# A change to a kernel

A Trainium2 kernel in raw Bass. Each change is traced through the code before it is run; then its result is given, and at the end why.

## The inputs

The reference program's inputs, by name, type and shape:

~~~text
x: float32 [32, 64, 512]
ctx_4096: float32 [32, 64, 512]
mask_BxSxS2_ff0: float32 [32, 64, 64]
g_xattn: float32 [1]
g_ffn: float32 [1]
L0_xattn_wq: float32 [512, 4096]
L0_xattn_wk: float32 [512, 1024]
L0_xattn_wv: float32 [512, 1024]
L0_xattn_wo: float32 [4096, 512]
L0_ffn_route_w: float32 [8, 512]
L0_ffn_A: float32 [8, 16, 512]
L0_ffn_Bw: float32 [8, 512, 16]
~~~

## The kernel

This version passes the check below. Parts that the changes do not touch are left out, as marked.

~~~python
from contextlib import ExitStack
import numpy as np
import concourse.bass as bass
from concourse import mybir
from concourse.alu_op_type import AluOpType as ALU
F32 = mybir.dt.float32
F32R = mybir.dt.float32r
ACT = mybir.ActivationFunctionType
AX = mybir.AxisListType
P = 128
BATCH, SEQ, DM = 32, 64, 512
HEADS, KV_HEADS, DH = 32, 8, 128
# ... lines 13 to 15 left out
KT = DM // P
GROUP = HEADS // KV_HEADS
HALVES, CHUNKS, SUBS = 2, 2, 2
ALL_CHUNKS = HALVES * CHUNKS
CHUNK = BATCH * SEQ // ALL_CHUNKS
CHUNK_TILES = CHUNK // P
HALF_TILES = CHUNKS * CHUNK_TILES
TILES = HALVES * HALF_TILES
CHUNK_SEQS = CHUNK // SEQ
SUB_SEQS = CHUNK_SEQS // SUBS
PAIRS = SUB_SEQS // 2
HEAD_PAIRS = GROUP // 2
ER = EXPERTS * RANK
ROUTED = EXPERTS + ER
GROUPS = HALVES * KV_HEADS
UNITS = GROUPS * CHUNKS
STEPS = UNITS * SUBS
HALF_STEPS = STEPS // 2
WIDE = STEPS - 4
ROWS = HEAD_PAIRS * SUB_SEQS
# ... lines 36 to 42 stand in the diff
COS, SIN, IDENT, RANKS = 0, SEQ, 2 * SEQ, 2 * SEQ + P
TABLE = RANKS + EXPERTS
V_PARTS = [(ch, tt) for ch in range(2) for tt in range(CHUNK_TILES)]
def keys_of(i):
    return [("k", i, h) for h in range(KV_HEADS)]
def values_of(i):
    return [("v", i, part) for part in range(len(V_PARTS))]
JOBS = [*keys_of(0), *values_of(0), *keys_of(1), *values_of(1), *values_of(2), *values_of(3), *keys_of(3), *keys_of(2)]
JOB_NO = {job: n for n, job in enumerate(JOBS)}
K_NO = {job: n for n, job in enumerate(j for j in JOBS if j[0] == "k")}
V_NO = {job: n for n, job in enumerate(j for j in JOBS if j[0] == "v")}
K_JOBS = len(K_NO)
VALUES_MADE = JOB_NO[values_of(3)[-1]] + 1
KEYS_3_MADE = JOB_NO[keys_of(3)[-1]] + 1
FIRST = [("wk", 0)] + [("ctx", 0, kt) for kt in range(KT)] + [("wk", 1)]
BEFORE_JOBS = len(FIRST)
SPLITS_BESIDE = {n: [("wk", n + 2)] for n in range(KV_HEADS - 2)}
for _kt in range(KT):
    SPLITS_BESIDE.setdefault(3 + _kt, []).append(("wv", _kt, 0))
    SPLITS_BESIDE.setdefault(7 + _kt, []).append(("wv", _kt, 1))
    SPLITS_BESIDE.setdefault(8 + _kt, []).append(("ctx", 1, _kt))
    SPLITS_BESIDE[22 + _kt] = [("ctx", 2, _kt)]
    SPLITS_BESIDE[33 + _kt] = [("ctx", 3, _kt)]
    SPLITS_BESIDE[57 + _kt] = [("wo", _kt)]
FIRST += [w for n in sorted(SPLITS_BESIDE) for w in SPLITS_BESIDE[n] if w[0] != "wo"]
NEAR = len(FIRST) - 2 * KT
AT_ONCE = BEFORE_JOBS + 3
FETCH_BESIDE = {}
for _n in sorted(SPLITS_BESIDE):
    for _w in SPLITS_BESIDE[_n]:
        if _w in FIRST[AT_ONCE:]:
            FETCH_BESIDE.setdefault(max(_n - 4, 0) if _n < 20 else _n - 8, []).append(_w)
X_PAIRS = [[("x", half, tt, c) for c in range(CHUNKS)] for half in range(HALVES) for tt in range(CHUNK_TILES)]
X_BESIDE = {8: 4, 11: 5, 13: 6, 16: 7, 32: 0, 35: 1, 38: 2, 41: 3}
X_COMBINE, X_TURN, X_PLACES = 1, 4, 3
X_ORDER = list(X_BESIDE.values())
X_NO = {pair: n for n, pair in enumerate(X_ORDER)}
X_FETCH = [6, 8, 9] + [n + X_TURN + 1 for n in list(X_BESIDE)[:-X_PLACES]]
RING = [("wo", n) for n in range(HEADS)]
RING_NO = {w: n for n, w in enumerate(RING)}
FIRST_NO = {w: n for n, w in enumerate(FIRST)}
SPLIT_NO = {w: n for n, w in enumerate(w for w in FIRST + RING)}
def low_on_vector(w):
    if w[0] == "wo":
        return w[1] < GROUP or w[1] % GROUP == 3
    return w[0] in ("ctx", "wk") or (w[0] == "wv" and w[2] == 1 and w[1] >= 2)
LOW_NO = {}
for _v in (True, False):
    LOW_NO.update({w: n for n, w in enumerate(w for w in FIRST + RING if low_on_vector(w) == _v)})
# ... lines 92 to 94 left out
PIECE_OF = {A: i for i, (first, n) in enumerate(PIECES) for A in range(first, first + n)}
# ... lines 96 to 114 left out
def sums_of(k):
    early, middle, late = products_of(k)
    done = [i for b, i in early]
    after = [i for b, i in late]
    b = (early or [(0, 0)])[0][0]
    return ([(b, j) for j, s in enumerate(SUMS) if s[1] in done], [(b, j) for j, s in enumerate(SUMS) if s[1] in after])
def ropes_of(k):
    early, late = sums_of(k)
    pending = sums_of(k - 1)[1] if k else [(1, 3)]
    pending = [q for q in pending if q[1] == 3]
    rest = [q for q in late if q[1] != 3]
    if len(early) == 2:
        return early[:1], early[1:], rest
    return pending, early, rest
Q_AFTER = {50: [(0, 0), (0, 1)], 51: [(0, 2)], 52: [(0, 3)], 53: [(0, 4), (0, 5)], 55: [(0, 6)],
# ... lines 130 to 135 stand in the diff
_blocks = []
for _G in range(GROUPS):
    for _hp in range(HEAD_PAIRS):
        if _G and _hp == 1:
            _free += [(Q_SLOT[_G - 1, h, 0], (_G - 1, 0)) for h in range(HEAD_PAIRS)]
        for _c in range(CHUNKS):
            _s, _user = _free.pop(0)
# ... lines 143 to 147 left out
for _n, _job in enumerate(JOBS):
# ... lines 149 to 153 left out
ROPE_NO = {rope: n for n, rope in enumerate(ROPES)}
# ... lines 155 to 157 left out
for _e in range(0, HALF_TILES, 2):
    _k = 30 + _e // 2
    place(_k, 3, "turn", _e)
    place(_k, 3, "turn", _e + 1)
    place(_k, 4, "route", _e)
    place(_k, 4, "route", _e + 1)
    place(_k, 6, "turn weighted", _e)
    place(_k, 6, "turn weighted", _e + 1)
# ... lines 166 to 172 left out
NORMS = [x for n in sorted(X_BESIDE) for x in X_PAIRS[X_BESIDE[n]]]
NORMS += [("expert", t) for t in range(TILES)]
NORM_NO = {norm: n for n, norm in enumerate(NORMS)}
def wo_late(k):
    G, r = divmod(k, 4)
    lot = [[GROUP * G + 2, GROUP * G + 3] if G else [], [GROUP * G + 4], [GROUP * G + 5], []][r]
    return [n for n in lot if n < HEADS] if G < KV_HEADS else []
def build(nc, x, ctx_T, mask, g_attn, g_ffn, wq, wk, wv, wo, routed_w, lora_b, table, out):
# ... lines 181 to 185 left out
    v_kept = nc.dram_tensor("v_kept", (ALL_CHUNKS, KV_HEADS, 2, P, CHUNK_TILES, DH), F32, kind="Internal").ap()
    wq_kept = nc.dram_tensor("wq_kept", (HEAD_PAIRS_ALL, P, BLOCKS, 2, 2, DH), F32, kind="Internal").ap()
    xB_kept = nc.dram_tensor("xB_kept", (BLOCKS, P, 2, 2, CHUNK), F32, kind="Internal").ap()
    wo_kept = nc.dram_tensor("wo_kept", (HEADS, P, 2, DM), F32, kind="Internal").ap()
    with ExitStack() as stack:
        def bank(name):
            return stack.enter_context(nc.psum_tensor(name, [P, 512], F32))
        def sem(name):
            return stack.enter_context(nc.semaphore(name))
        def sb_at(offset, name, shape, dt=F32):
            return nc.alloc_sbuf_tensor_at(name, shape, dt, offset=offset)
        xB = sb_at(2048, "xB", [P, BLOCKS, 2, 2, CHUNK], F32R)
        near_raw = sb_at(2048, "near_raw", [P, NEAR, 512])
        base = 2048 + 57344
        wv_s = sb_at(base, "wv_s", [P, 2, KT, KV_HEADS * DH], F32R)
        ctxT = [sb_at(base + 32768 + 16384 * i, f"ctxT{i}", [P, 2, KT, CHUNK], F32R) for i in range(2)]
        wk_s = sb_at(base + 65536, "wk_s", [P, KV_HEADS, 2, KT, DH], F32R)
        vst = sb_at(base + 98304, "vst", [P, VST, 2, 512], F32R)
        kst = sb_at(base + 114688, "kst", [P, KST, CHUNK])
        wq_s = sb_at(base, "wq_s", [P, 2, BLOCKS, 2, 2, DH], F32R)
        k_r = sb_at(base + 28672, "k_r", [P, 2, CHUNK])
        acc = sb_at(base + 32768, "acc", [P, HALF_TILES, DM])
        wo_s = [sb_at(base + place, f"wo_s{i}", [P, 2, DM], F32R)
                for i, place in enumerate((49152, 53248, 57344, 61440, 86016, 114688))]
# ... lines 210 to 231 stand in the diff
        tab = sb("tab", [P, TABLE])
        routedT = sb("routedT", [P, KT, ROUTED])
        lora_bT = sb("lora_bT", [P, DM])
        gates = sb("gates", [P, 2])
        gates_t = sb("gates_t", [P, 2])
        stats = sb("stats", [P, 4, 6])
        moments = sb("moments", [P, 4, 2])
        var_eps = sb("var_eps", [P, 4])
        rstd = sb("rstd", [P, 4])
        power = sb("power", [P, 1])
        neg_max = sb("neg_max", [P, 2, ROWS])
        row_sum = sb("row_sum", [P, 2, ROWS])
        row_inv = sb("row_inv", [P, 2, ROWS])
        top = sb("top", [P, 2, 2 + 2 * EXPERTS])
        assert cursor[0] <= 229344
        proj = [bank(f"proj{i}") for i in range(3)]
        small, score, turned = bank("small"), bank("score"), bank("turned")
        attn = [bank("attn0"), bank("attn1")]
        kv_banks = [score, turned] + attn
        table_in, gates_in, routed_in = sem("table_in"), sem("gates_in"), sem("routed_in")
        mask_in = [sem(f"mask_in{c}") for c in range(CHUNKS)]
        acc_in = [sem(f"acc_in{t}") for t in range(HALF_TILES)]
        x_in = [sem(f"x_in{i}") for i in range(X_PLACES)]
        first_in = [sem(f"first_in{i}") for i in range(len(FIRST))]
        xB_moved = [sem(f"xB_moved{i}") for i in range(BLOCKS)]
        raw_in = [sem(f"raw_in{i}") for i in range(RAW)]
        wq_raw_in = [sem(f"wq_raw_in{i}") for i in range(2)]
        wq_in = [sem(f"wq_in{i}") for i in range(2)]
        wo_in = [sem(f"wo_in{i}") for i in range(WO_SLOTS)]
        k_in = [sem(f"k_in{i}") for i in range(2)]
        v_in = [sem(f"v_in{i}") for i in range(2)]
        k_stored = [sem(f"k_stored{i}") for i in range(KST)]
        v_stored = [sem(f"v_stored{i}") for i in range(VST)]
        wq_stored = [sem(f"wq_stored{i}") for i in range(2)]
        wo_stored = [sem(f"wo_stored{i}") for i in range(WO_SLOTS)]
        stored = [sem(f"stored{t}") for t in range(HALF_TILES)]
        made, x_turned, produced, scored = sem("made"), sem("x_turned"), sem("produced"), sem("scored")
        probs_turned, values_used, out_projected = sem("probs_turned"), sem("values_used"), sem("out_projected")
        x1_turned, routed, weighted_turned, mixed = sem("x1_turned"), sem("routed"), sem("weighted_turned"), sem("mixed")
        gates_ready, x_high, raw_high, wq_high = sem("gates_ready"), sem("x_high"), sem("raw_high"), sem("wq_high")
        shifted, exponentials, probs_high, v_high = sem("shifted"), sem("exponentials"), sem("probs_high"), sem("v_high")
        copied, out_high = sem("copied"), sem("out_high")
        x1_copied, weighted_copied = sem("x1_copied"), sem("weighted_copied")
        raw_low_v, x_low, q_summed = sem("raw_low_v"), sem("x_low"), sem("q_summed")
        ln_stats, ln_moments, ln_var, ln_done = sem("ln_stats"), sem("ln_moments"), sem("ln_var"), sem("ln_done")
        times_cos, rope_added, masked, max_found = sem("times_cos"), sem("rope_added"), sem("masked"), sem("max_found")
        summed, inverted, probs_low, v_low = sem("summed"), sem("inverted"), sem("probs_low"), sem("v_low")
# ... lines 279 to 284 stand in the diff
        ident = tab[:, IDENT:IDENT + P]
        def raw_place(w):
            if w in RING_NO:
                return raw[:, RING_NO[w] % RAW, :]
            n = FIRST_NO[w]
# ... lines 290 to 296 stand in the diff
            if w[0] == "x":
                return x_in[x_number(w) % X_PLACES], 16 * CHUNKS * (x_number(w) // X_PLACES + 1)
            if w in FIRST_NO:
                return first_in[FIRST_NO[w]], 16
            return raw_in[RING_NO[w] % RAW], 16 * (RING_NO[w] // RAW + 1)
        def lows_made(w):
            return (raw_low_v if low_on_vector(w) else raw_low_g), LOW_NO[w] + 1
        def raw_source(w):
# ... lines 305 to 310 left out
            if w[0] == "wo":
                return wo[w[1] * DH:(w[1] + 1) * DH, :]
            return x_tiles[w[1] * HALF_TILES + w[3] * CHUNK_TILES + w[2]]
        def raw_halves(w):
# ... lines 315 to 317 left out
            if w[0] == "wk":
                return *(wk_s[:, w[1], part] for part in range(2)), here.rearrange("p (k n) -> p k n", k=KT)
            if w[0] == "wv":
                return *(wv_s[:, part, w[1], w[2] * 512:(w[2] + 1) * 512] for part in range(2)), here
            return wo_s[w[1] % WO_SLOTS][:, 0], wo_s[w[1] % WO_SLOTS][:, 1], here
        def wq_halves(b, piece):
            first, blocks = PIECES[piece]
            here = wq_s[:, b % 2, first:first + blocks]
            if piece == 0:
                src = wq_raw[:, b % 2, :, 0:DH].rearrange("p (b k) n -> p b k n", b=2)
            elif piece == 1:
                src = wq_raw[:, b % 2, 2:4, DH:2 * DH].unsqueeze(1)
            else:
                src = combined[:, first - S2:first - S2 + 2]
            return here[:, :, 0], here[:, :, 1], src
# ... lines 333 to 338 left out
        def expert_place(t):
            return late_s[:, t % 2, :] if t >= HALF_TILES and t % 4 >= 2 else expert_s[:, t % 2, :]
        def expert_banks(t):
            if t >= HALF_TILES:
                work = (score, turned) if t >= TILES - 2 else (small, proj[2])
                return proj[t % 2], work[t % 2]
            return (turned, score)[t % 2], (small, score)[t % 2]
        def by_seq(ap):
            return ap.rearrange("p (b s) -> p b s", s=SEQ)
        def rotated(r):
            return rot[:, r % 2, :]
        def chunk_of(u):
            G, c = divmod(u, CHUNKS)
            return G, c, (G // KV_HEADS) * CHUNKS + c
        def x_split(pair):
            tt = pair % CHUNK_TILES
            cols = slice(tt * P, (tt + 1) * P)
            for i, b in enumerate(proj):
                yield b[:, :].rearrange("p (b k t) -> p b k t", b=2, k=2), [
                    xB[:, 2 * i:2 * i + 2, part, :, cols] for part in range(2)]
            yield small[:, 0:2 * P].rearrange("p (b k t) -> p b k t", b=1, k=2), [
                xB[:, 6:7, part, :, cols] for part in range(2)]
        block = stack.enter_context(nc.Block())
        @block.sync
        def _(e):
            def fetch_raw(n):
                w = RING[n]
                if n >= RAW:
                    e.wait_ge(*lows_made(RING[n - RAW]))
                else:
                    e.wait_ge(x_turned, 4 * len(X_PAIRS))
                e.dma_start(raw_place(w), raw_source(w)).then_inc(raw_in[n % RAW], 16)
            def fetch_x(no):
                if no >= X_PLACES:
                    e.wait_ge(x_turned, 4 * (no - X_PLACES) + 4)
                for w in X_PAIRS[X_ORDER[no]]:
                    e.dma_start(x_place(w), raw_source(w)).then_inc(x_in[no % X_PLACES], 16)
# ... lines 376 to 384 left out
            def store_job(job):
# ... lines 386 to 390 left out
                else:
# ... lines 392 to 394 left out
                    for part in range(2):
                        e.dma_start(v_kept[i, 4 * ch:4 * ch + 4, part, :, tt, :].rearrange("g r d -> r g d"),
                                    vst[:, n % VST, part, :].rearrange("p (g d) -> p g d", g=4).bitcast(F32)).then_inc(
                                        v_stored[n % VST], 16)
            def fetch_mask(index):
                c = index % CHUNKS
                if index >= CHUNKS:
                    e.wait_ge(masked, 4 * (KV_HEADS - 1) + 2 * c + 2)
                e.dma_start(mask_sb[:, c], mask[index]).then_inc(mask_in[c], 16)
# ... lines 404 to 412 left out
            def fetch_keys(u):
                G, c, index = chunk_of(u)
                g = G % KV_HEADS
                if u >= 2:
                    e.wait_ge(scored, SUBS * (u - 1))
                if G < KV_HEADS:
                    n = K_NO["k", index, g]
                    e.wait_ge(k_stored[n % KST], 16 * (n // KST + 1))
                elif g == 0:
                    for slot in range(KST):
                        e.wait_ge(k_stored[slot], 16 * K_JOBS // KST)
                e.dma_start(k_r[:, u % 2, :], k_kept[g, index]).then_inc(k_in[u % 2], 16)
            def fetch_values(u):
# ... lines 426 to 432 stand in the diff
                for twin in range(2):
                    for part in range(2):
# ... lines 435 to 440 stand in the diff
            def fetch_wo(n):
                G, h = divmod(n - WO_SLOTS, GROUP)
                e.wait_ge(out_projected, GROUP * (2 * (4 * G + 3) + 1) + h + 1)
                m = n % HEADS
                e.wait_ge(wo_stored[m % WO_SLOTS], 16 * (m // WO_SLOTS + 1))
                if n - WO_SLOTS < HEADS:
# ... lines 447 to 455 left out
            def fetch_first(w):
                e.dma_start(raw_place(w).rearrange("p (k n) -> p k n", k=KT) if w[0] == "wk" else raw_place(w),
                            raw_source(w)).then_inc(first_in[FIRST_NO[w]], 16)
            def store_xB(B):
                e.wait_ge(x_low, 4 * CHUNK_TILES)
                e.dma_start(xB_kept[B].rearrange("p h k n -> p (h k n)"),
                            xB[:, B].rearrange("p h k n -> p (h k n)").bitcast(F32)).then_inc(xB_moved[B], 16)
            def fetch_xB(i):
                B = PRODUCTS[i][1]
                e.wait_ge(produced, BLOCKS * (HEAD_PAIRS_ALL - 1) + i + 1)
                e.wait_ge(xB_moved[B], 16)
                e.dma_start(xB[:, B].rearrange("p h k n -> p (h k n)").bitcast(F32),
                            xB_kept[B].rearrange("p h k n -> p (h k n)")).then_inc(xB_moved[B], 16)
            for w in FIRST[:BEFORE_JOBS]:
                fetch_first(w)
            e.dma_start(tab[:, :], table).then_inc(table_in, 16)
            for w in FIRST[BEFORE_JOBS:AT_ONCE]:
                fetch_first(w)
            ring = RAW
            for n, job in enumerate(JOBS):
                for no in range(len(X_PAIRS)):
                    if X_FETCH[no] == n:
                        fetch_x(no)
                if n == 48:
                    for i in range(RAW):
                        fetch_raw(i)
                for w in FETCH_BESIDE.get(n, ()):
                    fetch_first(w)
                if n == 12:
                    for c in range(CHUNKS):
                        fetch_mask(c)
                    for i, g in enumerate((g_attn, g_ffn)):
# ... lines 488 to 496 left out
                if n == 40:
                    e.wait_ge(*lows_made(("ctx", 3, KT - 1)))
                    fetch_wq_raw(0)
                    fetch_wq_raw(1)
                if n in (54, 58):
                    fetch_wq_raw(2 + (n - 54) // 4)
                if n in (51, 55):
                    store_wq((n - 51) // 4)
                if n == 50:
                    e.wait_ge(made, VALUES_MADE)
                    fetch_keys(0)
                    fetch_keys(1)
                if n == 60:
                    e.wait_ge(made, KEYS_3_MADE + 2)
                    fetch_values(0)
                    fetch_values(1)
            for n in range(KT):
                store_wo(n)
            e.wait_ge(made, len(JOBS))
            for t in range(HALF_TILES):
                fetch_acc(0, t)
            store_job(JOBS[-1])
            store_wq(2)
            for k in range(STEPS + 1):
                for n in wo_late(k - 1) if k else ():
                    store_wo(n)
                done = KT + sum(len(wo_late(j)) for j in range(k))
                while ring < min(len(RING), RAW + done):
                    fetch_raw(ring)
                    ring += 1
# ... lines 527 to 540 left out
                if k % 4 == 0:
                    G = k // 4
                    for n in range(max(GROUP * G + 2, HEADS), min(GROUP * G + 6, GROUP * GROUPS)):
                        fetch_wo(n)
                if k in (30, 32):
                    fetch_mask(CHUNKS + (k - 30) // 2)
# ... lines 547 to 554 left out
        def _(e):
# ... lines 556 to 559 left out
            def turn(b, at, src, rows=P, cols=1):
                for i in range(cols):
                    last = e.transpose(b[:, at + i * rows:at + (i + 1) * rows], src[:, i * P:(i + 1) * P], ident[0:rows, 0:rows])
                return last
            def make(n):
# ... lines 565 to 573 left out
                if n:
                    e.wait_ge(*lows_made(("ctx", i, KT - 1)))
                if kind == "k":
                    e.wait_ge(*lows_made(("wk", which)))
                for kt in range(KT):
# ... lines 579 to 583 left out
                    for m, (s, mv) in enumerate(SPLIT_PRODUCTS):
# ... lines 585 to 588 left out
                        last = e.matmul(b[:, :], stationary, moving, start=(kt == 0 and m == 0), stop=(kt == KT - 1 and m == 2))
                last.then_inc(made, 1)
            def turn_x(pair):
                c0, c1 = (x_place(w) for w in X_PAIRS[pair])
                T = combined[:, :, :, :].rearrange("p b k n -> p (b k n)")
                e.wait_ge(ln_done, NORM_NO[X_PAIRS[pair][1]] + 1)
                for i in range(4):
# ... lines 596 to 598 left out
                    if i == 0:
                        last = turn(b, 0, c0, cols=4)
                    elif i < 3:
                        e.wait_ge(x_combined, 4 * X_NO[pair] + 4)
                        last = turn(b, 0, T[:, (i - 1) * 512:i * 512], cols=4)
                    else:
                        last = turn(b, 0, c1[:, 256:512], cols=2)
                    last.then_inc(x_turned, 1)
            def product(b, i):
                A, B, where = PRODUCTS[i]
                if i == 0:
                    e.wait_ge(x_low, 4 * len(X_PAIRS))
# ... lines 611 to 632 left out
                for kt in range(2):
                    for m, (s, mv) in enumerate(SPLIT_PRODUCTS):
                        last = e.matmul(dst[:, :], wq_s[:, b % 2, A, s, kt, :], xB[:, B, mv, kt, :],
                                        start=(first and kt == 0 and m == 0), stop=(kt == 1 and m == 2), skip_group_check=True)
                last.then_inc(produced, 1)
            def scores(k):
                u, s = divmod(k, SUBS)
                G, c, index = chunk_of(u)
# ... lines 641 to 645 left out
                for hp in range(HEAD_PAIRS):
                    for b in range(SUB_SEQS):
                        seq = s * SUB_SEQS + b
                        col = (hp * SUB_SEQS + b) * SEQ
                        two_heads = q_r[Q_SLOT[G, hp, c]][:, seq, :, :].rearrange("p h s -> p (h s)")
                        last = e.matmul(score[:, col:col + SEQ], two_heads, k_r[:, u % 2, seq * SEQ:(seq + 1) * SEQ],
                                        start=True, stop=True)
                last.then_inc(scored, 1)
            def turn_probs(k):
                e.wait_ge(normalised, k + 1)
                free(turned)
                for bp in range(PAIRS):
                    for hp in range(HEAD_PAIRS):
                        src = (hp * PAIRS + bp) * P
                        dst = (bp * HEAD_PAIRS + hp) * P
                        last = e.transpose(turned[:, dst:dst + P], prob_of(k)[:, src:src + P], ident)
                last.then_inc(probs_turned, 1)
                drained[turned.name] = probs_low, 2 * k + 2
# ... lines 664 to 688 stand in the diff
                        e.wait_ge(*lows_made(("wo", n)))
                    else:
                        e.wait_ge(wo_in[n % WO_SLOTS], 16 * len([m for m in range(HEADS, n + 1) if (m - n) % WO_SLOTS == 0]))
                    for i, (s, m) in enumerate(SPLIT_PRODUCTS):
                        last = e.matmul(attn[bp][:, :], o_s[:, s, bp, h, :], wo_s[n % WO_SLOTS][:, m, :],
                                        start=(h == 0 and i == 0), stop=(h == GROUP - 1 and i == 2))
                    last.then_inc(out_projected, 1)
            def expert(what, t):
                at, par = expert_place(t), t % 2
                b_turn, b_work = expert_banks(t)
                if what == "turn":
# ... lines 700 to 708 left out
                    turn(b_turn, 0, at, cols=KT).then_inc(x1_turned, 1)
                    drained[b_turn.name] = x1_copied, t + 1
                elif what == "route":
# ... lines 712 to 721 left out
                    for i in range(KT):
                        last = e.matmul(b_work[:, 0:ROUTED], at[:, i * P:(i + 1) * P], routedT[:, i, :],
                                        start=(i == 0), stop=(i == KT - 1))
                    last.then_inc(routed, 1)
                elif what == "turn weighted":
                    e.wait_ge(weighted, t + 1)
                    turn(b_work, 0, at[:, 0:ER]).then_inc(weighted_turned, 1)
# ... lines 729 to 753 left out
            drained[turned.name] = times_cos, ROPE_NO[JOBS[-3]] + 1
            drained["attn"] = times_cos, ROPE_NO[JOBS[-1]] + 1
            for k in range(WIDE):
                first, middle, last = products_of(k)
# ... lines 758 to 779 left out
                for b, i in last[:1]:
                    product(b, i)
                between(k, 7)
                for b, i in last[1:]:
# ... lines 784 to 802 left out
            experts("turn", k)
# ... lines 804 to 808 left out
            experts("turn weighted", k)
            project_out(k + 2, 1)
            experts("turn", k + 1)
# ... lines 812 to 815 left out
            experts("turn weighted", k + 1)
            project_out(k + 3, 1)
            experts("turn", k + 2)
            experts("mix", k + 1)
            experts("route", k + 2)
            experts("turn", k + 3)
            experts("turn weighted", k + 2)
            experts("route", k + 3)
            experts("mix", k + 2)
            experts("turn weighted", k + 3)
            experts("mix", k + 3)
        @block.vector
        def _(e):
            def norm_begin(norm, src):
# ... lines 830 to 833 left out
                e.bn_stats(stats[:, i, :], src).then_inc(ln_stats, 1)
# ... lines 835 to 838 left out
            def norm_end(norm, dst, src):
# ... lines 840 to 842 left out
                e.tensor_scalar(dst, src, moments[:, i, 0:1], rstd[:, i:i + 1], ALU.subtract, ALU.mult).then_inc(ln_done, 1)
            def x_norms_begin(pair):
                for w in X_PAIRS[pair]:
                    e.wait_ge(*raw_here(w))
                    norm_begin(w, x_place(w))
            def x_norms_end(pair):
                for w in X_PAIRS[pair]:
                    norm_end(w, x_place(w), x_place(w))
            def x_lows(pair):
                for i, (src, (high, low)) in enumerate(x_split(pair)):
                    e.wait_ge(x_high, 4 * X_NO[pair] + i + 1)
                    e.tensor_tensor(low, src, high.bitcast(F32), ALU.subtract).then_inc(x_low, 1)
            def raw_low(w):
                if low_on_vector(w):
                    high, low, here = raw_halves(w)
                    e.wait_ge(raw_high, SPLIT_NO[w] + 1)
                    e.tensor_tensor(low, here, high.bitcast(F32), ALU.subtract).then_inc(raw_low_v, 1)
            def by_cos(r, dst, src):
                cos = tab[:, COS:COS + SEQ].unsqueeze(1).to_broadcast([P, CHUNK_SEQS, SEQ])
                e.wait_ge(shifted, r + 1)
                e.tensor_tensor(dst, src, cos, ALU.mult).then_inc(times_cos, 1)
# ... lines 864 to 867 left out
            def finish_job(n):
# ... lines 869 to 876 left out
                else:
                    v = V_NO[job]
                    high, low = (vst[:, v % VST, part, :] for part in range(2))
                    e.wait_ge(v_high, v + 1)
                    e.tensor_tensor(low, b[:, :], high.bitcast(F32), ALU.subtract).then_inc(v_low, 1)
# ... lines 882 to 907 left out
            def mask_scores(k):
                u, s = divmod(k, SUBS)
                G, c, index = chunk_of(u)
                m = mask_sb[:, c, s * SUB_SEQS:(s + 1) * SUB_SEQS, :].rearrange("p b k -> p (b k)").unsqueeze(1).to_broadcast(
                    [P, HEAD_PAIRS, SUB_SEQS * SEQ])
                e.wait_ge(scored, k + 1)
                e.wait_ge(mask_in[c], 16 * (index // CHUNKS + 1))
# ... lines 915 to 921 left out
            def sum_rows(k):
                e.wait_ge(exponentials, k + 1)
                e.tensor_reduce(row_sum[:, k % 2, :], by_row(k), AX.X, ALU.add).then_inc(summed, 1)
                e.wait_ge(summed, k + 1)
                e.reciprocal(row_inv[:, k % 2, :], row_sum[:, k % 2, :]).then_inc(inverted, 1)
            def prob_low(k):
# ... lines 928 to 940 stand in the diff
                G, c, index = chunk_of(u)
                tile = c * CHUNK_TILES + sub * PAIRS + bp
                e.wait_ge(out_projected, GROUP * (2 * k + bp + 1))
                if k < 4:
                    e.wait_ge(gates_ready, 1)
                e.wait_ge(acc_in[tile], 16 * (G // KV_HEADS + 1))
                if G % KV_HEADS:
                    e.wait_ge(x1_added, 2 * (k - CHUNKS * SUBS) + bp + 1)
                e.scalar_tensor_tensor(out=acc[:, tile, :], in0=attn[bp][:, :], scalar=gates_t[:, 0:1], in1=acc[:, tile, :],
                                       op0=ALU.mult, op1=ALU.add).then_inc(x1_added, 1)
            def expert_norms_begin(tiles):
                for t in tiles:
                    last = HALF_STEPS - 4 + HALF_STEPS * (t // HALF_TILES) + t % HALF_TILES // 2
                    e.wait_ge(x1_added, 2 * last + t % 2 + 1)
                    norm_begin(("expert", t), acc[:, t % HALF_TILES, :])
            def expert_norms_end(tiles):
                for t in tiles:
# ... lines 958 to 991 left out
            for w in FIRST[:BEFORE_JOBS] + SPLITS_BESIDE[0]:
                raw_low(w)
            for n in range(len(JOBS)):
# ... lines 995 to 1006 left out
                for w in SPLITS_BESIDE.get(n + 1, ()) if n + 1 < KEYS_3_MADE else ():
                    raw_low(w)
                finish_key(JOBS[n])
                for w in SPLITS_BESIDE.get(n, ()) if n >= KEYS_3_MADE else ():
# ... lines 1011 to 1020 left out
            for k in range(WIDE):
                early, late = sums_of(k)
                ropes = ropes_of(k)
                if k:
                    mask_scores(k)
                    attn_low(k - 1, 0)
                    attn_low(k - 1, 1)
                    for n in wo_late(k - 1):
                        raw_low(("wo", n))
# ... lines 1030 to 1063 left out
            attn_low(k - 1, 0)
            attn_low(k - 1, 1)
# ... lines 1066 to 1074 left out
            attn_low(k, 0)
            attn_low(k, 1)
# ... lines 1077 to 1082 left out
            attn_low(k + 1, 0)
            attn_low(k + 1, 1)
# ... lines 1085 to 1091 left out
            attn_low(k + 2, 0)
            attn_low(k + 2, 1)
# ... lines 1094 to 1099 left out
            attn_low(k + 3, 0)
            attn_low(k + 3, 1)
# ... lines 1102 to 1104 left out
            for bp in range(PAIRS):
                add_out(k + 3, bp)
                expert_norms_begin(tiles_of(k + 3)[bp:bp + 1])
# ... lines 1108 to 1114 left out
        def _(e):
            def x_highs(pair):
                for i, (src, (high, low)) in enumerate(x_split(pair)):
                    e.wait_ge(x_turned, 4 * X_NO[pair] + i + 1)
# ... lines 1119 to 1121 left out
                    elif X_NO[pair] == CHUNK_TILES:
                        for B in range(BLOCKS)[2 * i:2 * i + 2]:
                            e.wait_ge(xB_moved[B], 16)
                    e.activation(high, src, ACT.Copy).then_inc(x_high, 1)
            def raw_split(w):
                high, low, here = raw_halves(w)
# ... lines 1128 to 1130 left out
                if w[0] == "wo":
                    n = w[1]
                    if n < GROUP:
# ... lines 1134 to 1139 left out
                    else:
                        G, h = divmod(n - WO_SLOTS, GROUP)
                        e.wait_ge(out_projected, GROUP * (2 * (4 * G + 3) + 1) + h + 1)
                        e.wait_ge(wo_stored[n % WO_SLOTS], 16 * (n // WO_SLOTS))
                e.activation(high, here, ACT.Copy).then_inc(raw_high, 1)
            def wq_split(b, piece):
                high, low, src = wq_halves(b, piece)
# ... lines 1147 to 1154 left out
                e.activation(high, src, ACT.Copy).then_inc(wq_high, 1)
            def shift(r, src):
                half = DH // 2
# ... lines 1158 to 1160 left out
                e.activation(dst[0:half], src[half:DH], ACT.Copy)
                e.activation(dst[half:DH], src[0:half], ACT.Copy).then_inc(shifted, 1)
            def finish_job(n):
# ... lines 1164 to 1169 left out
                else:
# ... lines 1171 to 1173 left out
                    e.activation(vst[:, v % VST, 0, :], b[:, :], ACT.Copy).then_inc(v_high, 1)
            def copy_product(b, i):
                if i in COPIED_AFTER:
# ... lines 1177 to 1180 left out
                    e.activation(copies[:, copy, :], proj[PRODUCTS[i][2]][:, :], ACT.Copy).then_inc(copied, 1)
            def q_shift(b, j):
                e.wait_ge(q_summed, 4 * b + j + 1)
                shift(ROPE_NO["q", b, j], q_tile(b, j))
            def exponential(k):
                e.wait_ge(less_max, k + 1)
                e.activation(prob_of(k)[:, :], prob_of(k)[:, :], ACT.Exp).then_inc(exponentials, 1)
# ... lines 1188 to 1204 stand in the diff
                if what == "turn":
                    e.wait_ge(x1_turned, t + 1)
                    e.activation(at, b_turn[:, :], ACT.Copy).then_inc(x1_copied, 1)
                elif what == "turn weighted":
                    e.wait_ge(weighted_turned, t + 1)
                    e.activation(at[:, ER:ER + P], b_work[:, 0:P], ACT.Copy).then_inc(weighted_copied, 1)
            def between(k, at):
# ... lines 1212 to 1215 left out
            for n in range(len(JOBS)):
                for w in SPLITS_BESIDE.get(n, ()):
# ... lines 1218 to 1235 left out
            for k in range(WIDE):
                first, middle, last = products_of(k)
                ropes = ropes_of(k)
                between(k, 0)
                if k:
                    attn_high(k - 1, 0)
                    attn_high(k - 1, 1)
# ... lines 1243 to 1262 left out
                for p in last:
# ... lines 1264 to 1267 left out
                for n in wo_late(k):
                    raw_split(("wo", n))
# ... lines 1270 to 1274 left out
            attn_high(k - 1, 0)
            attn_high(k - 1, 1)
# ... lines 1277 to 1280 left out
            attn_high(k, 0)
            attn_high(k, 1)
            prob_high(k + 1)
            exponential(k + 2)
            attn_high(k + 1, 0)
            attn_high(k + 1, 1)
            prob_high(k + 2)
            exponential(k + 3)
            experts("turn", k)
            attn_high(k + 2, 0)
            attn_high(k + 2, 1)
            prob_high(k + 3)
            experts("turn weighted", k)
            experts("turn", k + 1)
            attn_high(k + 3, 0)
            attn_high(k + 3, 1)
            experts("turn weighted", k + 1)
            experts("turn", k + 2)
            experts("turn", k + 3)
            experts("turn weighted", k + 2)
            experts("turn weighted", k + 3)
        @block.gpsimd
        def _(e):
# ... lines 1304 to 1311 left out
            def raw_low(w):
                if not low_on_vector(w):
                    high, low, here = raw_halves(w)
                    e.wait_ge(raw_high, SPLIT_NO[w] + 1)
                    e.tensor_tensor(low, here, high.bitcast(F32), ALU.subtract).then_inc(raw_low_g, 1)
            def combine_weights(b):
                a11, a12 = wq_raw[:, b % 2, 0:2, 0:DH], wq_raw[:, b % 2, 2:4, 0:DH]
                a21, a22 = wq_raw[:, b % 2, 0:2, DH:2 * DH], wq_raw[:, b % 2, 2:4, DH:2 * DH]
# ... lines 1320 to 1323 left out
                else:
                    e.wait_ge(x_turned, 4 * len(X_PAIRS))
# ... lines 1326 to 1331 left out
            def weight_low(b, piece):
                high, low, src = wq_halves(b, piece)
                e.wait_ge(wq_high, 4 * b + piece + 1)
                e.tensor_tensor(low, src, high.bitcast(F32), ALU.subtract).then_inc(wq_low, 1)
            def combine_x(pair):
                c0, c1 = (x_place(w) for w in X_PAIRS[pair])
# ... lines 1338 to 1340 left out
                e.wait_ge(ln_done, NORM_NO[X_PAIRS[pair][1]] + 1)
                if no:
                    e.wait_ge(x_turned, 4 * no - 1)
# ... lines 1344 to 1349 left out
            def x_norms(pair):
                for w in X_PAIRS[pair]:
                    inverse_std(w)
            def by_sin(r):
                r3 = by_seq(rotated(r))
                sin = tab[:, SIN:SIN + SEQ].unsqueeze(1).to_broadcast([P, CHUNK_SEQS, SEQ])
# ... lines 1356 to 1359 left out
            def subtract_max(k):
                e.wait_ge(max_found, k + 1)
                e.tensor_tensor(by_row(k), by_row(k), neg_max[:, k % 2, :].unsqueeze(2).to_broadcast([P, ROWS, SEQ]),
                                ALU.add).then_inc(less_max, 1)
            def normalise(k):
                e.wait_ge(inverted, k + 1)
                e.tensor_tensor(by_row(k), by_row(k), row_inv[:, k % 2, :].unsqueeze(2).to_broadcast([P, ROWS, SEQ]),
# ... lines 1367 to 1370 left out
            for n in range(len(JOBS)):
# ... lines 1372 to 1374 left out
                for w in SPLITS_BESIDE.get(n, ()) if early else ():
                    raw_low(w)
                if n - X_COMBINE in X_BESIDE:
                    combine_x(X_BESIDE[n - X_COMBINE])
                if n in X_BESIDE:
                    x_norms(X_BESIDE[n])
                if JOBS[n][0] == "k":
                    by_sin(ROPE_NO[JOBS[n]])
                if n in ROPE_BESIDE:
# ... lines 1384 to 1389 stand in the diff
                    raw_low(w)
            normalise(0)
            for k in range(WIDE):
                ropes = ropes_of(k)
                pieces = weights_of(k)
                if k:
# ... lines 1396 to 1419 left out
                for n in wo_late(k):
                    raw_low(("wo", n))
# ... lines 1422 to 1437 left out
            for last in range(k + 1, STEPS):
                expert_norms(last)
def constants():
    half = DH // 2
    inv_freq = np.float32(1.0) / np.float32(ROPE_BASE) ** (np.arange(0, DH, 2, dtype=np.float32) / np.float32(DH))
    angle = np.arange(SEQ, dtype=np.float32)[None, :] * inv_freq.astype(np.float32)[:, None]
    table = np.zeros((P, TABLE), np.float32)
    table[:, COS:COS + SEQ] = np.concatenate([np.cos(angle), np.cos(angle)])
    table[:, SIN:SIN + SEQ] = np.concatenate([-np.sin(angle), np.sin(angle)])
# ... lines 1447 to 1449 left out
def kernel(**inputs):
# ... lines 1451 to 1453 left out
    laid = {
        "in_x": given["x"],
        "in_ctx_T": given["ctx_4096"].reshape(BATCH * SEQ, DM).T,
        "in_mask": np.tile(given["mask_BxSxS2_ff0"].reshape(ALL_CHUNKS, CHUNK_SEQS, SEQ, SEQ).transpose(0, 2, 1, 3), (1, 2, 1, 1)),
        "in_g_xattn": given["g_xattn"],
        "in_g_ffn": given["g_ffn"],
        "in_wq": given["L0_xattn_wq"].reshape(KT, P, HEAD_PAIRS_ALL, 2 * DH).transpose(2, 1, 0, 3),
        "in_wk": given["L0_xattn_wk"].reshape(KT, P, KV_HEADS, DH).transpose(2, 1, 0, 3),
        "in_wv": given["L0_xattn_wv"],
        "in_wo": given["L0_xattn_wo"],
        "in_routed_w": np.concatenate([given["L0_ffn_route_w"], given["L0_ffn_A"].reshape(ER, DM)]).T.reshape(
            KT, P, ROUTED).transpose(1, 0, 2),
        "in_lora_b": given["L0_ffn_Bw"].transpose(0, 2, 1).reshape(ER, DM),
# ... lines 1467 to 1473 left out
    args.append(nc.dram_tensor("out", (BATCH, SEQ, DM), F32, kind="ExternalOutput").ap())
# ... lines 1475 to 1477 left out
~~~

## The check

Each version is built for the chip and then run in the instruction-level simulator with its race detector on. The run must end, and the outputs must be finite and agree with the reference within bounds. A version can fail by a data race, a semaphore race, a deadlock, NaN or inf, wrong values, a read of memory that it has not written, or a refusal by the build. The simulator fills memory that was never written with NaN and refuses most reads of bytes that still belong to an earlier tile.

## Change 1, to the kernel above

~~~diff
--- before.py
+++ after.py
@@ -36,7 +36,7 @@
 SCALE = float(np.float32(1) / np.sqrt(np.float32(DH)))
 SPLIT_PRODUCTS = ((0, 0), (0, 1), (1, 0))
 TWIN_ROWS = (slice(0, SEQ), slice(SEQ, 2 * SEQ))
-RAW = 4
+RAW = 2
 WO_SLOTS = GROUP + 2
 Q_SLOTS = 6
 VST, KST = 4, 4
@@ -130,6 +130,7 @@
            56: [(1, 0), (1, 1)], 57: [(1, 2)], 58: [(1, 3)], 59: [(1, 4), (1, 5)], 61: [(1, 6)]}
 SUMS_BESIDE = {51: [(0, 0)], 54: [(0, 1), (0, 2)], 56: [(0, 3)], 57: [(1, 0)], 60: [(1, 1), (1, 2)], 62: [(1, 3)]}
 SCORES_AFTER = 62
+ZEROS_BESIDE = 54
 ROPE_BESIDE = {51: (0, 0), 54: (0, 1), 55: (0, 2), 56: (0, 3), 57: (1, 0), 60: (1, 1), 61: (1, 2)}
 Q_SLOT, Q_BEFORE = {}, {}
 _free = [(s, None) for s in range(Q_SLOTS)]
@@ -210,22 +211,25 @@
         v_s = sb_at(base + 65536, "v_s", [P, 2, 2, CHUNK_TILES, DH], F32R)
         p_high = sb_at(base + 73728, "p_high", [P, 2, 512], F32R)
         o_s = sb_at(base + 77824, "o_s", [P, 2, PAIRS, GROUP, P], F32R)
-        p_low = sb_at(base + 90112, "p_low", [P, 512], F32R)
         q_r = [sb_at(base + place, f"q_r{i}", [P, CHUNK_SEQS, 2, SEQ])
                for i, place in enumerate((98304, 102400, 106496, 110592, 94208, 118784))]
         wq_raw = sb_at(base + 122880, "wq_raw", [P, 2, KT, 2 * DH])
-        expert_s = sb_at(base + 131072, "expert_s", [P, 2, DM])
+        x_third = sb_at(base + 131072, "x_third", [P, 2, DM])
+        p_low = sb_at(base + 131072, "p_low", [P, PAIRS, 2, GROUP * SEQ], F32R)
         copies = sb_at(base + 135168, "copies", [P, 3, CHUNK])
         prob_even = sb_at(base + 141312, "prob_even", [P, 512])
         prob_odd = sb_at(base + 92160, "prob_odd", [P, 512])
         late_s = sb_at(base + 122880, "late_s", [P, 2, DM])
+        expert_s = sb_at(base + 126976, "expert_s", [P, 2, DM])
         far_raw = [sb_at(base + place, f"far_raw{i}", [P, KT, 512]) for i, place in enumerate((135168, 122880))]
         cursor = [base + 143360]
         def sb(name, shape, dt=F32):
             offset = cursor[0]
             cursor[0] += (4 * int(np.prod(shape[1:])) + 31) // 32 * 32
             return sb_at(offset, name, shape, dt)
+        x_near = sb_at(cursor[0], "x_near", [P, 2 * CHUNKS, 512])
         raw = sb("raw", [P, RAW, 512])
+        v_both = sb("v_both", [P, 2, CHUNK_TILES, DH], F32R)
         combined = sb("combined", [P, 4, 2, P])
         rot = sb("rot", [P, 2, CHUNK])
         mask_sb = sb("mask_sb", [P, CHUNKS, CHUNK_SEQS, SEQ])
@@ -279,6 +283,7 @@
         out_low, x1_added = sem("out_low"), sem("x1_added")
         top_found, top_ranked, rank_found, weight_set = sem("top_found"), sem("top_ranked"), sem("rank_found"), sem("weight_set")
         weighted, out_ready = sem("weighted"), sem("out_ready")
+        zeros_set = sem("zeros_set")
         power_set, ln_rstd, times_sin, less_max = sem("power_set"), sem("ln_rstd"), sem("times_sin"), sem("less_max")
         normalised, raw_low_g, wq_low = sem("normalised"), sem("raw_low_g"), sem("wq_low")
         wq_combined, x_combined = sem("wq_combined"), sem("x_combined")
@@ -290,7 +295,7 @@
             return near_raw[:, n, :] if n < NEAR else far_raw[(n - NEAR) // KT][:, (n - NEAR) % KT, :]
         def x_place(w):
             turn = x_number(w) % X_PLACES
-            return expert_s[:, w[3], :] if turn == X_PLACES - 1 else raw[:, CHUNKS * turn + w[3], :]
+            return x_third[:, w[3], :] if turn == X_PLACES - 1 else x_near[:, CHUNKS * turn + w[3], :]
         def x_number(w):
             return X_NO[X_PAIRS.index([w[:3] + (c,) for c in range(CHUNKS)])]
         def raw_here(w):
@@ -426,7 +431,9 @@
                 G, c, index = chunk_of(u)
                 g = G % KV_HEADS
                 if u >= 2:
-                    e.wait_ge(values_used, SUBS * (u - 1))
+                    e.wait_ge(values_used, PAIRS * SUBS * (u - 1))
+                else:
+                    e.wait_ge(x_turned, 4 * len(X_PAIRS))
                 if u == 0 or u == 1 or G == KV_HEADS:
                     for slot in range(VST):
                         e.wait_ge(v_stored[slot], 32 * len(range(slot, len(V_NO), VST)))
@@ -435,6 +442,7 @@
                         rows = TWIN_ROWS[twin if part == 0 else 1 - twin]
                         e.dma_start(v_s[rows, u % 2, twin, :, :].bitcast(F32),
                                     v_kept[index, g, part, TWIN_ROWS[twin]]).then_inc(v_in[u % 2], 16)
+                e.dma_start(v_both[:, u % 2, :, :].bitcast(F32), v_kept[index, g, 0]).then_inc(v_in[u % 2], 16)
             def store_wo(n):
                 e.wait_ge(*lows_made(("wo", n)))
                 e.dma_start(wo_kept[n], wo_s[n % WO_SLOTS][:, :, :].bitcast(F32)).then_inc(wo_stored[n % WO_SLOTS], 16)
@@ -664,25 +672,22 @@
             def times_values(k):
                 u, s = divmod(k, SUBS)
                 tiles = [s * PAIRS + bp for bp in range(PAIRS)]
-                e.wait_ge(v_in[u % 2], 64 * (u // 2 + 1))
+                e.wait_ge(v_in[u % 2], 80 * (u // 2 + 1))
                 e.wait_ge(probs_low, 2 * k + 2)
                 if k == 0:
                     e.wait_ge(*drained["attn"])
                 cols = [slice(bp * GROUP * SEQ, (bp + 1) * GROUP * SEQ) for bp in range(PAIRS)]
-                for twin in range(2):
+                for bp in range(PAIRS):
                     if k:
-                        e.wait_ge(x1_added, 2 * k - 1 + twin)
-                    for bp in range(PAIRS):
-                        e.matmul(attn[twin][:, cols[bp]], v_s[:, u % 2, twin, tiles[bp], :], p_high[:, twin, cols[bp]],
-                                 start=(bp == 0), stop=False, skip_group_check=True)
-                for bp in range(PAIRS):
-                    for twin, rows in enumerate(TWIN_ROWS):
-                        last = e.matmul(attn[twin][:, cols[bp]], v_s[rows, u % 2, twin, tiles[bp], :], p_low[rows, cols[bp]],
-                                        start=False, stop=True, skip_group_check=True)
-                last.then_inc(values_used, 1)
+                        e.wait_ge(x1_added, 2 * k - 1 + bp)
+                    for twin in range(2):
+                        e.matmul(attn[bp][:, cols[twin]], v_s[:, u % 2, twin, tiles[bp], :], p_high[:, twin, cols[bp]],
+                                 start=(twin == 0), stop=False, skip_group_check=True)
+                    e.matmul(attn[bp][:, :], v_both[:, u % 2, tiles[bp], :], p_low[:, bp].rearrange("p t n -> p (t n)"),
+                             start=False, stop=True, skip_group_check=True).then_inc(values_used, 1)
             def project_out(k, bp):
                 G = k // (CHUNKS * SUBS)
-                e.wait_ge(out_low, 2 * k + 2)
+                e.wait_ge(out_low, 2 * k + bp + 1)
                 for h in range(GROUP):
                     n = G * GROUP + h
                     if n < HEADS:
@@ -928,13 +933,16 @@
                 for twin, rows in enumerate(TWIN_ROWS):
                     e.wait_ge(probs_high, 2 * k + twin + 1)
                     if k:
-                        e.wait_ge(values_used, k)
-                    e.tensor_tensor(p_low[rows, :], turned[rows, :], p_high[rows, twin, :].bitcast(F32),
+                        e.wait_ge(values_used, PAIRS * k)
+                    else:
+                        e.wait_ge(zeros_set, 1)
+                    e.tensor_tensor(p_low[rows, :, twin, :], turned[rows, :].rearrange("p (b n) -> p b n", b=PAIRS),
+                                    p_high[rows, twin, :].bitcast(F32).rearrange("p (b n) -> p b n", b=PAIRS),
                                     ALU.subtract).then_inc(probs_low, 1)
-            def attn_low(k, twin):
-                src = attn[twin][:, :].rearrange("p (b h q) -> p b h q", b=PAIRS, h=GROUP)
-                high, low = (o_s[:, part, :, :, SEQ * twin:SEQ * twin + SEQ] for part in (0, 1))
-                e.wait_ge(out_high, 2 * k + twin + 1)
+            def attn_low(k, bp):
+                src = attn[bp][:, :].rearrange("p (t h q) -> p h t q", t=2, h=GROUP)
+                high, low = (o_s[:, part, bp, :, :].rearrange("p h (t q) -> p h t q", t=2) for part in (0, 1))
+                e.wait_ge(out_high, 2 * k + bp + 1)
                 e.tensor_tensor(low, src, high.bitcast(F32), ALU.subtract).then_inc(out_low, 1)
             def add_out(k, bp):
                 u, sub = divmod(k, SUBS)
@@ -1188,17 +1196,17 @@
             def prob_high(k):
                 e.wait_ge(probs_turned, k + 1)
                 if k:
-                    e.wait_ge(values_used, k)
+                    e.wait_ge(values_used, PAIRS * k)
                 for twin, rows in enumerate(TWIN_ROWS):
                     e.activation(p_high[TWIN_ROWS[1 - twin], twin, :], turned[rows, :], ACT.Copy)
                     e.activation(p_high[rows, twin, :], turned[rows, :], ACT.Copy).then_inc(probs_high, 1)
-            def attn_high(k, twin):
-                if twin == 0:
-                    e.wait_ge(values_used, k + 1)
-                    if k:
-                        e.wait_ge(out_projected, GROUP * 2 * k)
-                src = attn[twin][:, :].rearrange("p (b h q) -> p b h q", b=PAIRS, h=GROUP)
-                e.activation(o_s[:, 0, :, :, SEQ * twin:SEQ * twin + SEQ], src, ACT.Copy).then_inc(out_high, 1)
+            def attn_high(k, bp):
+                e.wait_ge(values_used, PAIRS * k + bp + 1)
+                if k:
+                    e.wait_ge(out_projected, GROUP * (2 * k - 1 + bp))
+                src = attn[bp][:, :].rearrange("p (t h q) -> p h t q", t=2, h=GROUP)
+                high = o_s[:, 0, bp, :, :].rearrange("p h (t q) -> p h t q", t=2)
+                e.activation(high, src, ACT.Copy).then_inc(out_high, 1)
             def expert(what, t):
                 at = expert_place(t)
                 b_turn, b_work = expert_banks(t)
@@ -1384,6 +1392,9 @@
                     by_sin(ROPE_NO["q", *ROPE_BESIDE[n]])
                 if n in COMBINED_BESIDE:
                     combine_weights(COMBINED_BESIDE[n])
+                if n == ZEROS_BESIDE:
+                    e.wait_ge(x_turned, 4 * len(X_PAIRS))
+                    e.memset(p_low[:, :, :, :].bitcast(F32), 0.0).then_inc(zeros_set, 1)
                 for w in WQ_BESIDE.get(n, ()):
                     weight_low(*w)
                 for w in SPLITS_BESIDE.get(n, ()) if not early else ():
~~~

### Trace

1. The diff in order:
 - `RAW` goes from 4 to 2: ring depth, `raw_in` count, shape of `raw`.
 - `ZEROS_BESIDE = 54` and semaphore `zeros_set` are new.
 - `p_low` moves from base+90112 to base+131072 with shape `[P, 2, 2, 256]`. `x_third` takes the old `expert_s` place, and `expert_s` moves to base+126976.
 - `x_near` lies over `raw` and the new `v_both`; `x_place` uses `x_near` and `x_third`.
 - `fetch_values` gains an `x_turned` wait, a `v_both` load and a rescaled `values_used` wait.
 - `times_values` is reorganised so that bank `attn[bp]` belongs to a pair, not a twin; `v_in` counts 80 and `values_used` rises twice a step.
 - `project_out`, `prob_low`, `attn_low`, `prob_high` and `attn_high` follow that layout.
 - GpSimd zeroes `p_low` at job 54.

2. Space. CHUNK is 512, CHUNK_TILES 4, PAIRS 2 and GROUP 4. Old `raw` was 4*512*4 = 8192 bytes. New `raw` is 4096 and `v_both` is 2*4*128*4 = 4096, so the cursor after them is unchanged and `assert cursor[0] <= 229344` sees the former total. `x_near` is 4*512*4 = 8192 bytes from the same start, exactly over both, with indices `CHUNKS * turn + w[3]` of 0 to 3.

3. Does new `p_low` meet another user? It spans 131072 to 135168, exactly `x_third`. `wq_raw` ends at 131072 and `copies` starts at 135168. X numbers 2 and 5 use `x_third`. The memset waits `x_turned, 4 * len(X_PAIRS)` = 32, meaning the last turn of all eight pairs. Those turns wait on `ln_done` and `x_combined`, so the Vector and GpSimd users precede it too. That line closes the reuse.

4. Does new `expert_s` destroy `wq_raw` slot 1 too early? It spans 126976 to 131072. `expert_norms_begin` for tile 0 waits for `x1_added` of step 28. Group 7 starts at step 28 and needs the queries of head pairs 14 and 15, whose products follow the splits of those raw weights. The second half has `wq_kept`. The exact fetch range is in left-out lines; the printed chain shows no conflict. `late_s` ends at 126976.

5. `raw` ring, first trips. In the sync stream, `ring = RAW` is now 2. At job 48, `for i in range(RAW): fetch_raw(i)` issues wo 0 and wo 1 only. With the old value it issued wo 0 to 3. The other printed call is in the step loop: `while ring < min(len(RING), RAW + done)`, where `done` starts at KT = 4, so at k = 0 it fetches 2, 3, 4 and 5.

6. Who needs wo 2 before that? `SPLITS_BESIDE[57 + _kt] = [("wo", _kt)]` puts the splits of wo 0 to 3 at jobs 57 to 60, still in the job loop of 64 jobs. For wo 2 the wait pair is `raw_in[RING_NO[w] % RAW], 16 * (RING_NO[w] // RAW + 1)`: `raw_in[0]` at 32. `fetch_raw(0)` gives 16. The second 16 must come from `fetch_raw(2)`. For wo 3, `raw_in[1]` must likewise reach 32.

7. Can sync reach `fetch_raw(2)`? Between the job loop and the step loop stands `for n in range(KT): store_wo(n)`. `store_wo(2)` begins with `e.wait_ge(*lows_made(("wo", 2)))`. `low_on_vector` is true for `w[1] < GROUP`, so this waits on `raw_low_v` at `LOW_NO + 1` for wo 2. Vector's `raw_low` for it waits `raw_high` at `SPLIT_NO + 1`, which Scalar raises in `raw_split` only after the raw piece is there. That piece is the one sync has not yet fetched.

8. Could a different increment satisfy the wait? `raw_low_v` is raised only by Vector's `raw_low`, one per piece; wo 0 and wo 1 leave it two short of the four that the stores want, and no later Vector piece precedes wo 2 in that list. `raw_in[0]` is fed only by `fetch_raw` of even ring numbers. The passing version had all four fetched at job 48, so its `store_wo` loop was satisfiable there; the constants `RAW` and `KT` were equal, and the diff parts them.

9. Could sync be freed from elsewhere? The wait in `raw_split` falls in left-out lines 1128 to 1130, and lines 488 to 496 of the sync job loop are also left out. An extra ring fetch there would break the cycle. However, `ring` is set to `RAW` just before that loop and the printed advance of it is after `store_wo`; the earlier depth needed no extra fetch, and the diff adds none. On the printed lines the cycle is: sync at `store_wo(2)` → Vector low of wo 2 → Scalar high of wo 2 → `raw_in[0]` at 32 → `fetch_raw(2)`, behind sync's own wait. Scalar halting near job 59 also holds back the last jobs, so sync may stop somewhat earlier on `made` or a store; the cycle then still closes through Scalar, `raw_in[0]` at 32 and `fetch_raw(2)` behind sync's own wait.

10. Remaining places. New `v_in` count: four quarter loads plus `v_both` is 5*16 = 80. Unit u reuses its slot after `values_used` reaches 4*(u-1), which is 2(u-1) steps at two each. For u = 2 that is 4, both steps of unit 0. The first loads wait `x_turned`, closing `v_both` over `x_near`.

11. PSUM in `times_values`. For each bank the first matmul has `start=(twin == 0)`, clearing the bank's bits, so the twin 1 columns overwrite, as the Trainium skill's PSUM page states for clear bits; then the 512-column `v_both` product adds. The low operand has its off-diagonal rows zeroed and `prob_low` writes only `p_low[rows, :, twin, :]`, so seqs do not mix. `zeros_set` guards k = 0. The arithmetic closes.

12. Waits on the reorganised pair. At k = 5, bp = 1, `attn_high` wants `values_used` 12 and `out_projected` 4*10 = 40, the count after step 4's second pair. `times_values` for bp 1 wants `x1_added` 10, the last of step 4. `project_out` wants `out_low` 12. Each pair's bank and `o_s` slice are covered by its own count. Later ring trips also keep pace: wo 6 and 7, split at step 4, are fetched at k = 3, when `done` is 6.

13. Weighing. The value layout and buffer moves hold in every printed wait. The fault is the ring depth: two fetches before a loop that must store four projected weights. It is independent of timing, met on every schedule before the first step. The forecast is a deadlock, with the hidden lines of the sync job loop as the only reservation.

Verdict before the run: it deadlocks (chance of passing: 10 in 100).

### Result

The version deadlocked.

~~~text
DeadlockException: Deadlock detected!
simulate(): machine quiescent with 18 timeline(s) still parked — deadlock:
  core 0 I-12599: parked on SemWait { wait: SyncWait { sync_type: semaphore, id: 155, ant_name: Some("raw_in0"), wait_mode: sem_ge_imm, wait_value: Some(32), wait_reg: None }, receive_overhead_ns: 4 }
  core 0 I-14936: parked on SemWait { wait: SyncWait { sync_type: semaphore, id: 210, ant_name: Some("shifted"), wait_mode: sem_ge_imm, wait_value: Some(33), wait_reg: None }, receive_overhead_ns: 35 }
  core 0 I-2379: parked on SemWait { wait: SyncWait { sync_type: semaphore, id: 220, ant_name: Some("q_summed"), wait_mode: sem_ge_imm, wait_value: Some(7), wait_reg: None }, receive_overhead_ns: 12 }
[cut]
~~~

## Trying a fix

Steps 5 to 9 found this fault. `raw_in0` at 32 is step 6's wait for wo 2, beside job 59; `shifted` 33 is rope 32, job 59's key, and `q_summed` 7 the sum (1, 2) beside job 60. Both lie behind Scalar. The message is cut.

~~~diff
--- before.py
+++ after.py
@@ -480,5 +480,5 @@
             for w in FIRST[BEFORE_JOBS:AT_ONCE]:
                 fetch_first(w)
-            ring = RAW
+            ring = KT
             for n, job in enumerate(JOBS):
                 for no in range(len(X_PAIRS)):
@@ -488,4 +488,6 @@
                     for i in range(RAW):
                         fetch_raw(i)
+                if n in (58, 59):
+                    fetch_raw(n - 56)
                 for w in FETCH_BESIDE.get(n, ()):
                     fetch_first(w)
~~~

wo 2 and 3 now load at sync's jobs 58 and 59, behind the lows of wo 0 and 1 that Vector makes beside jobs 57 and 58, so Scalar finds them at 59 and 60. `ring = KT` prevents a second load; the step loop then starts at 4. No space changes. The risks are a left-out wait of sync ahead of these loads, a tighter ring around step 5, and a fault in the value layout that the deadlock hid. Chance of passing: 82 in 100.

The patched version passed the check.

The run confirms the missing fetches; the patched version was not run on a chip. The patch cures the fault and keeps `RAW = 2`. It adds an order: sync waits for the lows of wo 0 and 1 inside the job loop, so `fetch_wq_raw(3)` at job 58 now stands behind the first. The link from rope 32 to job 59 rests on the left-out list `ROPES`. Neither hunk was tested alone.

## Why change 1 failed

The working kernel was protected by `RAW` and `KT` both being 4: the job-48 loop had already queued every piece that the `store_wo` loop needs. With the depth at 2 that loop no longer covers them.

The rule comes from the code: a wait cannot be met by a fetch queued behind a wait that depends on it. The Trainium skill's hang page lists unsatisfiable semaphore waits as a cause of hangs, so a chip would hang too (not run).

The trace in hindsight. The forecast was right. Steps 5 to 8 decided it. One step is false: step 12 says wo 6 and 7 "are fetched at k = 3, when `done` is 6". At k = 2, `done` is 4 + 1 = 5 and the limit is 7, so wo 6 is fetched there; only wo 7 is fetched at k = 3. The ring still keeps pace. Step 9 rested on left-out sync lines; the deadlock settles that they fetch no wo 2 in time. Where sync itself parks stays open. Step 4 also leaned on left-out fetch lines; the patched version passes with those buffer moves, which settles nothing about a chip.

To carry over. When a ring's depth is cut, find for each entry beyond the new depth the fetch that now brings it, and check that no wait ahead of that fetch on the fetching engine depends on that entry.
